# A change to a kernel

A Trainium2 kernel in raw Bass. Each change is traced through the code before it is run; then its result is given, and at the end why.

## The inputs

From the reference program:

~~~python
kernel_name = 'mk_vit_tower_d2_tok_img1024_r4_121459'
~~~

The reference program's inputs, by name, type and shape:

~~~text
x: float32 [16, 3, 96, 96]
L0_tok_W: float32 [256, 768]
L0_tok_b: float32 [256]
L0_tok_cls_token: float32 [1, 1, 256]
L0_tok_pos_enc: float32 [1, 37, 256]
L0_attn_w_up: float32 [1024, 256]
L0_attn_conv_w: float32 [512, 1, 4]
L0_attn_conv_b: float32 [512]
L0_attn_w_q: float32 [128, 4, 4]
L0_attn_w_k: float32 [128, 4, 4]
L0_attn_w_v: float32 [128, 4, 4]
L0_attn_w_ig: float32 [4, 1536]
L0_attn_b_ig: float32 [4]
L0_attn_w_fg: float32 [4, 1536]
L0_attn_b_fg: float32 [4]
L0_attn_ln_w: float32 [4, 128]
L0_attn_skip: float32 [512]
L0_attn_w_down: float32 [256, 512]
L0_ffn_router_w: float32 [256, 64]
L0_ffn_shared_gate_w: float32 [256, 128]
L0_ffn_shared_up_w: float32 [256, 128]
L0_ffn_shared_down_w: float32 [128, 256]
L0_ffn_expert_gate_k: float32 [64, 256, 128]
L0_ffn_expert_up_k: float32 [64, 256, 128]
L0_ffn_expert_down_k: float32 [64, 128, 256]
L1_attn_Wq: float32 [256, 256]
L1_attn_bq: float32 [256]
L1_attn_Wk: float32 [256, 256]
L1_attn_bk: float32 [256]
L1_attn_Wv: float32 [256, 256]
L1_attn_bv: float32 [256]
L1_attn_Wo: float32 [256, 256]
L1_ffn_w1: float32 [1024, 256]
L1_ffn_conv_w: float32 [1024, 1, 3]
L1_ffn_conv_b: float32 [1024]
L1_ffn_w2: float32 [256, 1024]
~~~

## The kernel

This version passes the check below. Parts that the changes do not touch are left out, as marked.

~~~python
from contextlib import ExitStack
import concourse.bass as bass
from concourse import mybir
F32 = mybir.dt.float32
F16 = mybir.dt.float16
BF16 = mybir.dt.bfloat16
ALU = mybir.AluOpType
ACT = mybir.ActivationFunctionType
AX = mybir.AxisListType.X
B, PATCHES, POS = 16, 36, 37
T = B * POS
HB = B // 2
HT = HB * POS
G, GT = B // 2, 2 * POS
D, DC = 256, 2
TOK_K = 6
INNER_C = 4
DH = 128
CONV = 4
E = 64
WE = 768
H1, HD1 = 16, 16
H1C = 8
SPILL = 64
PTW = 112
QH = 9
FC = 8
PARTS = ((0, 0), (0, 1), (1, 0))
TAP_ORDER, POOL_TAPS = (0, 2, 3, 1, 5, 6, 4, 7), (1, 4)
MAGIC = 1.5 * 2.0 ** 23
NEG = -1.0e30
QK_SCALE = float(DH) ** -0.5
COLS = {}
# ... lines 34 to 39 left out
NCOLS = _n
def vit_tower(nc: bass.Bass, patches, tok_w, pos, cols, w_up, blocks, blocks_t, w_gates, w_down,
              w_router, w_shared, w_experts, l1_w, rope, ffn_w1, ffn_w2, out):
    with ExitStack() as ctx:
        def sb(name, shape, dt=F32):
            return ctx.enter_context(nc.sbuf_tensor(name, shape, dt))
        def sem(name):
            return ctx.enter_context(nc.semaphore(name))
        bank = [ctx.enter_context(nc.psum_tensor(f"bank{i}", [128, 512], F32)) for i in range(8)]
# ... lines 49 to 58 left out
        ident = sb("ident", [128, 128])
        zero_w = sb("zero_w", [128, 128], F16)
        ident_h = sb("ident_h", [128, 128], F16)
        mean_w = sb("mean_w", [128, 128])
        ones = sb("ones", [128, 128])
# ... lines 64 to 66 left out
        causal = sb("causal", [GT, INNER_C, GT], BF16)
        restart_mul = sb("restart_mul", [INNER_C, B, POS])
        restart_add = sb("restart_add", [INNER_C, B, POS])
        magic_col = sb("magic_col", [128, 1])
        minus_magic = sb("minus_magic", [128, 1])
        eps_col = sb("eps_col", [128, 1])
        h = sb("h", [128, DC, T])
        xn = sb("xn", [128, DC, T])
        sq = sb("sq", [128, DC, T])
        rstd = sb("rstd", [128, T])
        root_warm = sb("root_warm", [128, 5])
        posb = sb("posb", [128, DC, POS])
        cls0 = sb("cls0", [128, DC])
        w1q = sb("w1q", [128, DC, 1024], BF16)
        w2q = sb("w2q", [128, FC, D], BF16)
        wabs = sb("wabs", [128, 2])
        wscale = sb("wscale", [128, 2])
        wmean = sb("wmean", [128, 2])
        arena = sb("arena", [128, 24064])
        where = [0]
        def take(n, start=None):
            if start is not None:
                where[0] = start
            a = where[0]
            where[0] += n
            assert where[0] <= 24064, where
            return arena[:, a:a + n]
# ... lines 94 to 100 left out
        EXPERTS_AT = where[0]
# ... lines 102 to 179 left out
        tsc = sb("tsc", [GT, 2, G])
        def col(name, i=0, rows=slice(0, 128)):
            a = COLS[name][0] + i
            return colp[rows, a:a + 1]
# ... lines 184 to 191 left out
        vec_step = sem("vec_step")
        act_step = sem("act_step")
        wscaled, wmean_done, wq_done = sem("wscaled"), sem("wmean_done"), sem("wq_done")
        wabs_done = sem("wabs_done")
        wmean_mm = sem("wmean_mm")
        bd_done = sem("bd_done")
        tok_mm = sem("tok_mm")
        h_ready = sem("h_ready")
        ln_mean, ln_cent, ln_sq = sem("ln_mean"), sem("ln_cent"), sem("ln_sq")
        ln_var, ln_std, xn_ready = sem("ln_var"), sem("ln_std"), sem("xn_ready")
        geff_mm, geff_done = sem("geff_mm"), sem("geff_done")
        up_mm, xm_done, zs_done = sem("up_mm"), sem("xm_done"), sem("zs_done")
        conv_first, conv_done, xc_ready = sem("conv_first"), sem("conv_done"), sem("xc_ready")
        qk_mm, qkhi_done, qklo_done = sem("qk_mm"), sem("qkhi_done"), sem("qklo_done")
        gates_mm, gts_done = sem("gates_mm"), sem("gts_done")
        v_mm, v_done, vlo_done = sem("v_mm"), sem("v_done"), sem("vlo_done")
        absf_done, lnf_done, arow_done = sem("absf_done"), sem("lnf_done"), sem("arow_done")
        hcoef_done, hnv_done = sem("hcoef_done"), sem("hnv_done")
        arow_in, mrow_in, gate_hi, gate_rest, gate_mid, mid_placed = (
# ... lines 211 to 216 left out
        skip_done, ht_mm, hst_done, down0_mm = sem("skip_done"), sem("ht_mm"), sem("hst_done"), sem("down0_mm")
# ... lines 218 to 232 left out
        pt_mm, pt_done, pv_mm, ot_done = sem("pt_mm"), sem("pt_done"), sem("pv_mm"), sem("ot_done")
        ott_mm, oT_done, wo_mm = sem("ott_mm"), sem("oT_done"), sem("wo_mm")
# ... lines 235 to 243 left out
        block = ctx.enter_context(nc.Block())
        def half(x, c, hf):
            return x[:, c, hf * HT:(hf + 1) * HT]
        def images(ap):
            return ap.rearrange("p (b t) -> p b t", t=POS)
        LOOPS = E // 4 - 1
        @block.sync
        def _(sp):
            for i in range(3):
                k = slice(2 * i, 2 * i + 2)
                sp.dma_start(tokw[:, k, :], tok_w[:, k, :]).then_inc(ld_patch[i], 16)
                sp.dma_start(patch_sb[:, k, :], patches[:, k, :]).then_inc(ld_patch[i], 16)
            sp.dma_start(posw[:, :, :], pos).then_inc(ld_first, 16)
            sp.dma_start(colp[:, :], cols).then_inc(ld_first, 16)
            for dst, src in ((blk[:, :, :], blocks), (blk_t[:, :, :], blocks_t), (wg[:, :, :], w_gates),
                             (wup[:, :, :], w_up), (wdn[:, :, :], w_down)):
                sp.dma_start(dst, src).then_inc(ld_attn, 16)
            sp.dma_start(wrt[:, :, :], w_router).then_inc(ld_ffn, 16)
            for s in range(2):
                sp.dma_start(stage[:, 2 * s:2 * s + 2, :], w_experts[:, 2 * s:2 * s + 2, :]).then_inc(ld_stage[s], 16)
            for dst, src in ((wraw1[:, :, :], ffn_w1), (l1w[:, :, :, :], l1_w), (ropew[:, :, :], rope)):
                sp.dma_start(dst, src).then_inc(ld_bit, 16)
            sp.wait_ge(up_mm, 16)
            sp.dma_start(wraw2, ffn_w2).then_inc(ld_bit, 16)
            sp.wait_ge(geff_mm, 1)
            sp.dma_start(shared_w, w_shared).then_inc(ld_ffn, 16)
            with sp.Fori(0, LOOPS) as it:
                for s in range(2):
                    sp.wait_ge(wlo_done, it * 4 + 2 * s + 3)
                    sp.dma_start(stage[:, 2 * s:2 * s + 2, :],
                                 w_experts[:, bass.ds(it * 4 + 4 + 2 * s, 2), :]).then_inc(ld_stage[s], 16)
            for hf in range(2):
                sp.wait_ge(h_ready, 16 + 2 * hf + 2)
                tok = slice(hf * HT, (hf + 1) * HT)
                sp.dma_start(out[:, :, tok], h[:, :, tok]).then_inc(stored, 16)
            sp.wait_ge(stored, 32)
        @block.gpsimd
        def _(pool):
            steps = [0]
            def link(ins):
                steps[0] += 1
                ins.then_inc(pool_step, 1)
                pool.wait_ge(pool_step, steps[0])
            def select(x, compare, fill, base, pattern, by, source=None):
                return pool.affine_select(out=x, in_=x if source is None else source, compare_op=compare, fill=fill,
                                          base=base, pattern=pattern, channel_multiplier=by)
# ... lines 290 to 335 left out
            def split_low(w, slot, n):
                pool.wait_ge(whi_done, n + 1)
                pool.tensor_tensor(wlo[:, slot, :], w, whi[:, slot, :], ALU.subtract).then_inc(wlo_done, 1)
            split_low(shared_w[:, :], 3, 0)
            for e in range(3):
# ... lines 341 to 346 left out
            for i in range(3):
                pool.wait_ge(l1hi_done, i + 1)
                at = slice(2 * i, 2 * i + 2)
                pool.tensor_tensor(l1lo[:, at], l1w[:, at, :, :], l1hi[:, at], ALU.subtract).then_inc(l1lo_done, 1)
            pool.wait_ge(xn_ready, 6)
            pool.memset(xd_flat[:, 4 * DC * T:4 * DC * T + SPILL], 0.0)
            pool.memset(qm_flat[:, 2 * DC * B * QH * POS:2 * DC * B * QH * POS + SPILL], 0.0)
# ... lines 354 to 368 left out
            U = 3 * POS
            for n in range(G):
                pool.wait_ge(p_high, n + 1)
                pool.tensor_tensor(ph[0:U, n % 2, :, 1, :], pr[0:U, n % 2, :, :], ph[0:U, n % 2, :, 0, :],
                                   ALU.subtract).then_inc(p_done, 1)
            for c in POOL_TAPS:
                pool.wait_ge(fconv_first, c + 1)
                for k in (0, 2):
                    to, of = (slice(1, POS), slice(0, POS - 1)) if k == 0 else (slice(0, POS - 1), slice(1, POS))
                    into, tap = images(h2[:, c, :])[:, :, to], images(tapped)[:, :, 0:POS - 1]
                    link(pool.tensor_scalar(tap, images(hid[:, c, :])[:, :, of], col("ffn_conv_w", 3 * c + k), None, ALU.mult))
                    ins = pool.tensor_tensor(into, into, tap, ALU.add)
                    if k == 0:
                        link(ins)
                ins.then_inc(fconv_pool, 1)
                pool.wait_ge(fconv_pool, POOL_TAPS.index(c) + 1)
        @block.tensor
        def _(pe):
            def layer_norm(n):
                for hf in range(2):
                    pe.wait_ge(h_ready, 4 * n + 2 * hf + 2)
                    for c in range(DC):
                        mm = pe.matmul(bank[4 + hf][:, 0:HT], mean_w[:, :], half(h, c, hf), start=c == 0, stop=c == DC - 1)
                    mm.then_inc(ln_mean, 1)
                for hf in range(2):
                    pe.wait_ge(ln_sq, 2 * n + hf + 1)
                    for c in range(DC):
                        mm = pe.matmul(bank[6 + hf][:, 0:HT], mean_w[:, :], half(sq, c, hf), start=c == 0, stop=c == DC - 1)
                    mm.then_inc(ln_var, 1)
            for i in range(3):
                pe.wait_ge(ld_patch[i], 32)
                for hf in range(2):
                    for m in range(DC):
                        for k in (2 * i, 2 * i + 1):
                            mm = pe.matmul(bank[2 * hf + m][:, 0:HB * PATCHES], tokw[:, k, m * 128:(m + 1) * 128],
                                           patch_sb[:, k, hf * HB * PATCHES:(hf + 1) * HB * PATCHES],
                                           start=k == 0, stop=k == TOK_K - 1)
                        if i == 2:
                            mm.then_inc(tok_mm, 1)
# ... lines 408 to 410 left out
            for n in range(16):
                hf, m = n // 8, (n % 8) // 2 + 4 * (n % 2)
                if n % 8 == 0:
                    pe.wait_ge(xn_ready, hf + 1)
                if n >= 4:
                    pe.wait_ge((xm_done, zs_done)[n % 2], n // 2 - 1)
# ... lines 417 to 440 left out
            for n in range(16):
# ... lines 442 to 445 left out
                pe.matmul(bank[n % 4][:, 0:HT], bd[:, 4 * kind + c, :], half(xc, c, hf),
                          start=True, stop=True).then_inc(qk_mm, 1)
            pe.wait_ge(geff_done, 1)
            pe.wait_ge(vlo_done, 8)
# ... lines 450 to 456 left out
            def scores(g):
# ... lines 458 to 469 left out
                if g == 0:
                    pe.wait_ge(wabs_done, 2)
                    pe.matmul(bank[7][:, 64:66], ones[:, :], wabs[:, :], start=True, stop=True).then_inc(wmean_mm, 1)
                    pe.wait_ge(arow_done, 2)
                    pe.wait_ge(mid_placed, 2)
# ... lines 475 to 478 left out
                pe.matmul(dst[:, 0:INNER_C * GT], ident_b[:, :], causal[:, :, :],
                          start=False, stop=True).then_inc(e_mm, 1)
            pe.wait_ge(consts, 2)
            scores(0)
# ... lines 483 to 513 left out
                                      ident[0:GT, 0:GT])
                mm.then_inc(ht_mm, 1)
            for hf in range(2):
                pe.wait_ge(hst_done, G // 2 * (hf + 1))
                for m in range(DC):
                    for k in range(INNER_C):
                        mm = pe.matmul(bank[(2, 3, 6, 7)[2 * hf + m]][:, 0:HT], wdn[:, k, m * 128:(m + 1) * 128], half(hst, k, hf),
                                       start=k == 0, stop=k == INNER_C - 1)
                    mm.then_inc(down0_mm, 1)
            layer_norm(1)
            pe.wait_ge(ld_ffn, 32)
            pe.wait_ge(xn_ready, 4)
            for g in range(G):
                for k in range(DC):
                    mm = pe.matmul(bank[7][0:GT, g * E:(g + 1) * E], xn[:, k, g * GT:(g + 1) * GT], wrt[:, k, :],
                                   start=k == 0, stop=k == DC - 1)
            mm.then_inc(route_mm, 1)
            def into_hidden(dst, slot, at, hf, done):
                n = 0
                for k in range(DC):
                    w_at = slice(at + k * 128, at + (k + 1) * 128)
                    for w, x in ((whi, xhi), (whi, xlo), (wlo, xhi)):
                        mm = pe.matmul(dst[:, 0:HT], w[:, slot, w_at], half(x, k, hf), start=n == 0, stop=n == 5)
                        n += 1
                mm.then_inc(done, 1)
            def down(slot, hf, n, last=False):
                pe.wait_ge(alo_done, n + 1)
                s = hf
                for m in range(DC):
                    w_at = slice(512 + m * 128, 512 + (m + 1) * 128)
                    for i, (w, x) in enumerate(((whi, ahi), (whi, alo), (wlo, ahi))):
                        mm = pe.matmul(bank[2 * hf + m][:, 0:HT], w[:, slot, w_at], x[:, s, :],
                                       start=False, stop=last and i == 2, skip_group_check=True)
                mm.then_inc(down_mm, 1)
# ... lines 548 to 562 left out
            pe.wait_ge(maskt_done, 1)
            def four_experts(it, last=False):
                r = 0
                for j in range(4):
# ... lines 567 to 621 left out
            U = 3 * POS
# ... lines 623 to 640 left out
            def turn(b):
                pe.wait_ge(p_done, b // 2 + 1)
                if b >= 2:
                    pe.wait_ge(pt_done, b - 1)
                for u in range(6):
                    mm = pe.transpose(bank[2 + b % 2][0:2 * POS, 56 * u:56 * (u + 1)].bitcast(F16)[:, 0:U],
                                      ph[0:U, (b // 2) % 2, (b % 2) * 6 + u, :, :].rearrange("p w t -> p (w t)"),
                                      ident_h[0:U, 0:U])
                mm.then_inc(pt_mm, 1)
            def outputs_back(hf):
                if hf == 0:
                    pe.wait_ge(v1lo_done, 8)
                else:
                    pe.wait_ge(pt_done, B)
                for c in range(DC):
                    for b in range(HB):
                        if c == 0:
                            pe.wait_ge(ot_done, hf * HB + b + 1)
                        mm = pe.transpose(bank[6 - 4 * hf + c][:, b * POS:(b + 1) * POS],
                                          otok[0:POS, hf * HB + b, c * 128:(c + 1) * 128], ident[0:POS, 0:POS])
                    mm.then_inc(ott_mm, 1)
            def project(hf, m):
                pe.wait_ge(oT_done, 2 * hf + 2)
                for k in range(DC):
                    mm = pe.matmul(bank[6 - 6 * hf + m][:, 0:HT], l1w[:, 5, k, m * 128:(m + 1) * 128], half(oT, k, hf),
                                   start=k == 0, stop=k == DC - 1)
                mm.then_inc(wo_mm, 1)
            att_scores(0)
            att_scores(1)
            pe.wait_ge(v1lo_done, 8)
            turn(0)
            for b in range(B):
# ... lines 673 to 682 left out
                    pe.wait_ge(ot_done, b - 1)
                for hh in range(H1):
                    c, q = hh // H1C, hh % H1C
                    at = (3 * c + q // 3) * PTW + q % 3 * POS
                    dst = bank[4 + b % 2][0:POS, hh * HD1:(hh + 1) * HD1]
                    feat = slice(hh * HD1, (hh + 1) * HD1)
                    pe.matmul(dst, pT[0:2 * POS, b % 2, at:at + POS], v1[0:2 * POS, 0, b, feat], start=True, stop=False)
                    mm = pe.matmul(dst, pT[0:POS, b % 2, at:at + POS], v1[0:POS, 1, b, feat], start=False, stop=True)
                mm.then_inc(pv_mm, 1)
                if b == HB:
                    outputs_back(0)
            outputs_back(1)
            for m in range(DC):
                project(1, m)
            layer_norm(3)
            def token_scales(n):
                pe.wait_ge(amax_done, n + 1)
                for g in range(G):
                    b = bank[(4, 5)[g // 4]]
                    mm = pe.transpose(b[0:GT, (g % 4) * 128:(g % 4 + 1) * 128], amax[:, g * GT:(g + 1) * GT], ident[:, :])
                mm.then_inc(amaxt_mm, 1)
                pe.wait_ge(tsc_done, n + 1)
                pe.transpose(bank[6][0:2 * G, 0:GT], tsc[:, :, :].rearrange("p a g -> p (a g)"),
                             ident[0:GT, 0:GT]).then_inc(tsct_mm, 1)
                for kind in range(2):
                    pe.wait_ge(tsct_done, 2 * n + kind + 1)
                    for hf in range(2):
                        pe.matmul(bank[4 + 2 * kind + hf][:, 0:HT], ones[0:2 * G, :],
                                  spread[:, kind, 4 * hf:4 * hf + 4, :].rearrange("p g t -> p (g t)"),
                                  start=True, stop=True).then_inc(bc_mm, 1)
            token_scales(0)
            pe.wait_ge(wq_done, 2)
# ... lines 715 to 735 left out
        @block.scalar
        def _(a):
            def layer_norm(n):
                a.activation(root_warm[:, n:n + 1], eps_col[:, :], ACT.Sqrt)
                for hf in range(2):
                    a.wait_ge(ln_cent, 2 * n + hf + 1)
                    a.activation(sq[:, :, hf * HT:(hf + 1) * HT], xn[:, :, hf * HT:(hf + 1) * HT], ACT.Square).then_inc(ln_sq, 1)
                for hf in range(2):
                    a.wait_ge(ln_var, 2 * n + hf + 1)
                    a.activation(rstd[:, hf * HT:(hf + 1) * HT], bank[6 + hf][:, 0:HT], ACT.Sqrt,
                                 bias=eps_col[:, :]).then_inc(ln_std, 1)
            a.wait_ge(consts, 1)
            layer_norm(0)
            for n in range(8):
                a.wait_ge(up_mm, 2 * n + 2)
                hf, c = n // 4, n % 4
                a.activation(half(zs, c, hf), bank[(2 * n + 1) % 4][:, 0:HT], ACT.Silu).then_inc(zs_done, 1)
            for c in range(INNER_C):
                a.wait_ge(xm_done, 5 + c)
                a.activation(cacc[:, c, :], xm[:, c, :], ACT.Identity, bias=col("conv_b", c),
# ... lines 756 to 763 left out
            for n in range(16):
# ... lines 765 to 767 left out
                if kind:
                    a.activation(k_hl[:, at:at + HT], bank[n % 4][:, 0:HT], ACT.Copy).then_inc(qkhi_done, 1)
                else:
                    a.activation(q_hl[:, at:at + HT], bank[n % 4][:, 0:HT], ACT.Copy, scale=QK_SCALE).then_inc(qkhi_done, 1)
            a.wait_ge(ld_bit, 64)
            for i, (raw, free) in enumerate(((wraw1, sq), (wraw2, xn))):
# ... lines 774 to 778 left out
            a.wait_ge(act_step, 1)
            a.activation(lf[:, 1, :], lf[:, 1, :], ACT.Ln, bias=ones[0:INNER_C, 0:1]).then_inc(lnf_done, 1)
            a.wait_ge(arow_in, 1)
            a.activation(a3[0:INNER_C, 0:T], arow[:, :], ACT.Copy).then_inc(gate_hi, 1)
# ... lines 783 to 792 left out
            def decay(g):
                a.wait_ge(e_mm, g + 1)
                if g >= 2:
                    a.wait_ge(c_done, g - 1)
                a.activation(dmat[:, g % 2, :, :], bank[2 + g % 2][0:GT, 0:INNER_C * GT], ACT.Exp).then_inc(d_done, 1)
            def weights_high(g):
                a.wait_ge(c_done, g + 1)
                if g >= 2:
                    a.wait_ge(hv_mm, g - 1)
                    a.wait_ge(c_split, g - 1)
                a.activation(c_hl[:, g % 2, 0, 0:INNER_C * GT], cmat[:, g % 2, :], ACT.Copy).then_inc(c_high, 1)
# ... lines 804 to 836 left out
            def split_high(slot, reads):
                a.activation(whi[:, slot, :], stage[:, slot, :], ACT.Copy).then_inc(whi_done, 1)
# ... lines 839 to 842 left out
            def silu(b, s, n):
                a.wait_ge(gate_mm, n + 1)
                a.activation(sg[:, s, :], b[:, 0:HT], ACT.Silu).then_inc(silu_done, 1)
# ... lines 846 to 894 left out
            U = 3 * POS
            def exps(n):
                a.wait_ge(sc_sub, n + 1)
                a.activation(pr[0:U, n % 2, :, :], pr[0:U, n % 2, :, :], ACT.Exp, scale=1.0 / 16.0).then_inc(sc_exp, 1)
            def outputs(b):
                a.wait_ge(pv_mm, b + 1)
                a.activation(otok[0:POS, b, :], bank[4 + b % 2][0:POS, 0:D], ACT.Copy).then_inc(ot_done, 1)
            def quotients_high(n):
                a.wait_ge(quot_done, n + 1)
                if n >= 2:
                    a.wait_ge(pt_mm, 2 * (n - 1))
                a.activation(ph[0:U, n % 2, :, 0, :], pr[0:U, n % 2, :, :], ACT.Copy).then_inc(p_high, 1)
            def outputs_back(hf):
                for c in range(DC):
                    a.wait_ge(ott_mm, 2 * hf + c + 1)
                    a.activation(half(oT, c, hf), bank[6 - 4 * hf + c][:, 0:HT], ACT.Identity, bias=col("bv", c)).then_inc(oT_done, 1)
# ... lines 911 to 930 left out
            layer_norm(3)
            a.wait_ge(xn_ready, 8)
            a.activation(habs[:, 1, :], xn[:, 1, :], ACT.Abs).then_inc(habs_done, 1)
            for s in range(FC + 2):
                if s < FC:
# ... lines 936 to 949 left out
            for i in range(3):
                hf, c = i // 2, i % 2 * 4
                block_of = h2[:, c:c + 4, hf * HT:(hf + 1) * HT]
                a.wait_ge(clipped, i + 1)
                a.activation(block_of, block_of, ACT.Identity, bias=magic_col[:, :]).then_inc(rounded, 1)
                a.wait_ge(rounded, i + 1)
                a.activation(h2q[:, c:c + 4, hf * HT:(hf + 1) * HT], block_of, ACT.Identity,
                             bias=minus_magic[:, :]).then_inc(h2q_done, 1)
        @block.vector
        def _(d):
            steps = [0]
            def link(ins):
                steps[0] += 1
                ins.then_inc(vec_step, 1)
                d.wait_ge(vec_step, steps[0])
            def magnitude(out, x):
                return d.scalar_tensor_tensor(out=out, in0=x, scalar=-1.0, in1=x, op0=ALU.mult, op1=ALU.max)
            def layer_norm(n):
                for hf in range(2):
                    tok = slice(hf * HT, (hf + 1) * HT)
                    d.wait_ge(h_ready, 4 * n + 2 * hf + 2)
                    d.wait_ge(ln_mean, 2 * n + hf + 1)
                    d.tensor_tensor(xn[:, :, tok], h[:, :, tok],
                                    bank[4 + hf][:, 0:HT].unsqueeze(1).broadcast_to([128, DC, HT]), ALU.subtract).then_inc(ln_cent, 1)
                for hf in range(2):
                    tok = slice(hf * HT, (hf + 1) * HT)
                    d.wait_ge(ln_std, 2 * n + hf + 1)
                    link(d.reciprocal(rstd[:, tok], rstd[:, tok]))
                    d.tensor_tensor(xn[:, :, tok], xn[:, :, tok],
                                    rstd[:, tok].unsqueeze(1).broadcast_to([128, DC, HT]), ALU.mult).then_inc(xn_ready, 1)
            def add_to_h(banks, done, first):
                for hf in range(2):
                    for m in range(DC):
                        d.wait_ge(done, first + 2 * hf + m + 1)
                        d.tensor_tensor(half(h, m, hf), half(h, m, hf), banks[2 * hf + m][:, 0:HT], ALU.add).then_inc(h_ready, 1)
            d.wait_ge(consts, 3)
            d.wait_ge(ld_first, 32)
            for m in range(DC):
                d.tensor_scalar(posb[:, m, :], posw[:, m, :], col("tok_b", m), None, ALU.add)
                link(d.tensor_tensor(cls0[:, m:m + 1], col("cls", m), posw[:, m, 0:1], ALU.add))
                d.tensor_copy(images(h[:, m, :])[:, :, 0:1], cls0[:, m:m + 1].unsqueeze(1).broadcast_to([128, B, 1]))
            for hf in range(2):
                for m in range(DC):
                    d.wait_ge(tok_mm, 2 * hf + m + 1)
                    d.tensor_tensor(images(half(h, m, hf))[:, :, 1:POS],
                                    bank[2 * hf + m][:, 0:HB * PATCHES].rearrange("p (b t) -> p b t", t=PATCHES),
                                    posb[:, m, 1:POS].unsqueeze(1).broadcast_to([128, HB, PATCHES]), ALU.add).then_inc(h_ready, 1)
            layer_norm(0)
            for n in range(8):
                hf, c = n // 4, n % 4
                d.wait_ge(up_mm, 2 * n + 1)
                d.tensor_copy(half(xm, c, hf), bank[(2 * n) % 4][:, 0:HT]).then_inc(xm_done, 1)
            d.wait_ge(geff_mm, 1)
            d.tensor_copy(geff[:, :, :].rearrange("p a b -> p (a b)"), bank[4][:, :]).then_inc(geff_done, 1)
            for c in range(INNER_C):
                d.wait_ge(conv_first, c + 1)
                for back in range(1, CONV):
# ... lines 1007 to 1013 left out
                for n in (2 * c, 2 * c + 1):
                    d.wait_ge(v_done, n + 1)
                    d.tensor_tensor(v[0:GT, 1, n, :], bank[5 + n % 3][0:GT, :], v[0:GT, 0, n, :], ALU.subtract).then_inc(vlo_done, 1)
            for n in range(16):
                c, hf, kind = n // 4, (n // 2) % 2, n % 2
                d.wait_ge(qkhi_done, n + 1)
                hi, lo = c * T + hf * HT, (INNER_C + c) * T + hf * HT
                if kind:
                    d.tensor_tensor(k_hl[:, lo:lo + HT], bank[n % 4][:, 0:HT], k_hl[:, hi:hi + HT], ALU.subtract).then_inc(qklo_done, 1)
                else:
                    d.scalar_tensor_tensor(out=q_hl[:, lo:lo + HT], in0=bank[n % 4][:, 0:HT], scalar=QK_SCALE,
                                           in1=q_hl[:, hi:hi + HT], op0=ALU.mult, op1=ALU.subtract).then_inc(qklo_done, 1)
            d.memset(k_hl[:, 2 * INNER_C * T:2 * INNER_C * T + SPILL], 0.0)
            for hf in range(2):
# ... lines 1028 to 1036 left out
            link(d.tensor_tensor_scan(lcum[:, :], restart_mul[:, :, :].rearrange("p b t -> p (b t)"), lf[:, 3, :], 0.0,
                                      ALU.mult, ALU.add))
            d.tensor_tensor(arow[:, :], gts[0:INNER_C, :], lcum[:, :], ALU.subtract).then_inc(arow_in, 1)
            d.wait_ge(arow_in, 1)
            d.tensor_tensor_scan(mrow[:, :], restart_add[:, :, :].rearrange("p b t -> p (b t)"), arow[:, :], NEG,
                                 ALU.add, ALU.max).then_inc(mrow_in, 1)
            d.wait_ge(gate_hi, 1)
            d.tensor_tensor(rrow[:, 0, :], arow[:, :], a3[0:INNER_C, 0:T], ALU.subtract).then_inc(gate_rest, 1)
            d.wait_ge(mrow_in, 1)
            d.wait_ge(gate_hi, 2)
# ... lines 1047 to 1056 left out
            def weights(g):
                d.wait_ge(d_done, g + 1)
                d.wait_ge(s_mm, g + 1)
                if g >= 2:
                    d.wait_ge(c_split, g - 1)
                d.tensor_tensor(cmat[:, g % 2, :], bank[g % 2][0:GT, 0:INNER_C * GT],
                                dmat[:, g % 2, :, :].rearrange("p c s -> p (c s)"), ALU.mult).then_inc(c_done, 1)
            def weights_low(g):
                d.wait_ge(c_done, g + 1)
                d.wait_ge(c_high, g + 1)
                high, low = (c_hl[:, g % 2, w, 0:INNER_C * GT] for w in range(2))
                d.tensor_tensor(low, cmat[:, g % 2, :], high, ALU.subtract).then_inc(c_split, 1)
            def aggregate(g):
                d.wait_ge(hstat_done, g + 1)
                for n in range(g * INNER_C, (g + 1) * INNER_C):
                    ins = d.bn_aggr(mv[:, n, :], stat[:, n, :])
                return ins
# ... lines 1074 to 1103 left out
            for g in range(G):
                n = g * INNER_C + c
                d.tensor_scalar(hraw[0:GT, g, c * DH:(c + 1) * DH], hraw[0:GT, g, c * DH:(c + 1) * DH],
                                mv[:, n, 0:1], tiny[:, 5, n:n + 1], ALU.subtract, ALU.mult).then_inc(hnv_done, 1)
            d.wait_ge(skip_done, INNER_C)
            for g in range(G):
                d.wait_ge(ht_mm, g + 1)
                tok = slice(g * GT, (g + 1) * GT)
                link(d.tensor_tensor(hst[:, :, tok], bank[g % 2][:, 0:INNER_C * GT].rearrange("p (c t) -> p c t", c=INNER_C),
                                     zs[:, :, tok], ALU.mult))
                d.tensor_tensor(hst[:, :, tok], hst[:, :, tok], xc[:, :, tok], ALU.add).then_inc(hst_done, 1)
            add_to_h(bank[2:4] + bank[6:8], down0_mm, 0)
            layer_norm(1)
            for hf in range(2):
                tok = slice(hf * HT, (hf + 1) * HT)
                d.wait_ge(xhi_done, hf + 1)
                d.tensor_tensor(xlo[:, :, tok], xn[:, :, tok], xhi[:, :, tok], ALU.subtract).then_inc(xlo_done, 1)
            d.wait_ge(aff_done, 1)
            for g in range(G):
                ins = d.max(top[:, g, :], aff[:, g, :])
            link(ins)
# ... lines 1125 to 1131 left out
            link(d.tensor_copy(mask_hl[:, :, 0:E], rest[:, :, :]))
            d.tensor_tensor(mask_hl[:, :, E:2 * E], rest[:, :, :], mask_hl[:, :, 0:E], ALU.subtract).then_inc(mask_done, 1)
            def hidden(up_bank, mask_bank, s, n):
                d.wait_ge(silu_done, n + 1)
# ... lines 1136 to 1146 left out
                d.wait_ge(ahi_done, n + 1)
                d.tensor_tensor(alo[:, s, :], act[:, s, :], ahi[:, s, :], ALU.subtract).then_inc(alo_done, 1)
            hidden(bank[5], None, 0, 0)
            hidden(bank[7], None, 1, 1)
# ... lines 1151 to 1153 left out
            def four_experts(it):
                for j in range(4):
                    for hf in range(2):
                        r = 3 * (2 * j + hf)
                        hidden(bank[4 + (r + 1) % 4], bank[4 + (r + 2) % 4], hf, it * 8 + (2 * j + hf + 2))
            with d.Fori(0, LOOPS) as it:
                four_experts(it)
            four_experts(LOOPS)
            for hf in range(2):
                d.wait_ge(down_mm, 2 * E + 1 + hf)
                for m in range(DC):
                    d.tensor_tensor(half(h, m, hf), half(h, m, hf), bank[2 * hf + m][:, 0:HT], ALU.add).then_inc(h_ready, 1)
            layer_norm(2)
            def low_part(n):
                qk, hf, m = n // 4, n // 2 % 2, n % 2
                hl = (q1_hl, k1_hl)[qk]
                d.wait_ge(rope_hi, n + 1)
                d.tensor_tensor(half(hl[:, 1], m, hf), rsum[:, n % 2, :], half(hl[:, 0], m, hf), ALU.subtract).then_inc(rope_done, 1)
            for hf in range(2):
                d.wait_ge(xdhi_done, hf + 1)
                im = slice(hf * HB, (hf + 1) * HB)
                d.tensor_tensor(xdup[:, 1, :, im, 0, :], xn[:, :, hf * HT:(hf + 1) * HT].rearrange("p c (b t) -> p c b t", t=POS),
                                xdup[:, 0, :, im, 0, :], ALU.subtract).then_inc(xdlo_done, 1)
            n = 0
            for qk in range(2):
# ... lines 1179 to 1196 left out
            def v1_low(n):
                d.wait_ge(v1hi_done, n + 1)
                d.tensor_tensor(v1[0:POS, 1, 2 * n:2 * n + 2, :], bank[4 + n % 4][0:POS, :].rearrange("p (b m) -> p b m", b=2),
                                v1[0:POS, 0, 2 * n:2 * n + 2, :], ALU.subtract).then_inc(v1lo_done, 1)
            for hh in range(4, H1C):
                v1_low(2 * hh - 8)
# ... lines 1203 to 1208 left out
            U = 3 * POS
            def scores_of(n):
                return bank[n % 2][0:U, 0:12 * POS].rearrange("p (n t) -> p n t", t=POS)
            def subtract_max(n):
                d.wait_ge(sc_mm, n + 1)
                link(d.tensor_reduce(smx[0:U, n % 2, 0, :], scores_of(n), AX, ALU.max))
                d.tensor_tensor(pr[0:U, n % 2, :, :], scores_of(n),
                                smx[0:U, n % 2, 0, :].unsqueeze(2).broadcast_to([U, 12, POS]), ALU.subtract).then_inc(sc_sub, 1)
            subtract_max(0)
            subtract_max(1)
            def quotients(n):
                d.wait_ge(sc_exp, n + 1)
                e = pr[0:U, n % 2, :, :]
                link(d.tensor_reduce(smx[0:U, n % 2, 1, :], e, AX, ALU.add))
                link(d.reciprocal(smx[0:U, n % 2, 2, :], smx[0:U, n % 2, 1, :]))
                d.tensor_tensor(e, e, smx[0:U, n % 2, 2, :].unsqueeze(2).broadcast_to([U, 12, POS]), ALU.mult).then_inc(quot_done, 1)
            quotients(0)
            for n in range(G):
                if n + 1 < G:
                    quotients(n + 1)
                if n + 2 < G:
                    d.wait_ge(p_done, n + 1)
                    subtract_max(n + 2)
            add_to_h(bank[6:8] + bank[0:2], wo_mm, 0)
            layer_norm(3)
            def token_scales(n):
                for i in range(2):
                    if i == 0:
                        d.wait_ge(amaxt_mm, n + 1)
                    ins = d.tensor_reduce(tmx[:, 4 * i:4 * i + 4], bank[4 + i][0:GT, :].rearrange("p (g f) -> p g f", g=4), AX, ALU.max)
                link(ins)
                link(d.tensor_scalar(tsc[:, 1, :], tmx[:, :], 1e-5, 1.0 / 127.0, ALU.max, ALU.mult))
                d.reciprocal(tsc[:, 0, :], tsc[:, 1, :]).then_inc(tsc_done, 1)
                d.wait_ge(tsct_mm, n + 1)
                for kind in range(2):
                    d.tensor_tensor(spread[:, kind, :, :], bank[6][0:2 * G, 0:GT].unsqueeze(1).broadcast_to([2 * G, G, GT]),
                                    ident[0:2 * G, kind * G:(kind + 1) * G].unsqueeze(2).broadcast_to([2 * G, G, GT]),
                                    ALU.mult).then_inc(tsct_done, 1)
            def inverse_scales(n):
                d.wait_ge(bc_mm, 4 * n + 4)
                for i in range(2):
                    ins = d.tensor_scalar(binv[:, i * HT:(i + 1) * HT], bank[6 + i][:, 0:HT], wmean[:, n:n + 1], None, ALU.mult)
                ins.then_inc(bc_done, 1)
            def quantize(dst, src, hf, done, by):
                n = src.shape[1]
                link(d.tensor_tensor(src, src, bank[4 + hf][:, 0:HT].unsqueeze(1).broadcast_to([128, n, HT]), ALU.mult))
                link(d.tensor_scalar(src, src, 127.0, -128.0, ALU.min, ALU.max))
                d.tensor_scalar(dst, src, MAGIC, MAGIC, ALU.add, ALU.subtract).then_inc(done, by)
            d.wait_ge(xn_ready, 8)
            link(magnitude(habs[:, 0, :], xn[:, 0, :]))
            d.wait_ge(habs_done, 1)
# ... lines 1260 to 1267 left out
            def outer_taps(c):
                d.wait_ge(fconv_first, c + 1)
                for k in (0, 2):
                    to, of = (slice(1, POS), slice(0, POS - 1)) if k == 0 else (slice(0, POS - 1), slice(1, POS))
                    into = images(h2[:, c, :])[:, :, to]
                    ins = d.scalar_tensor_tensor(out=into, in0=images(hid[:, c, :])[:, :, of],
                                                 scalar=col("ffn_conv_w", 3 * c + k), in1=into,
                                                 op0=ALU.mult, op1=ALU.add)
                    if k == 0:
                        link(ins)
                ins.then_inc(fconv_done, 1)
            def maximum(i):
                d.wait_ge(habs_done, i + 2)
                if i == 0:
                    link(d.tensor_copy(amax, habs[:, TAP_ORDER[0], :]))
                else:
                    ins = d.tensor_tensor(amax, amax, habs[:, TAP_ORDER[i], :], ALU.max)
                    if i < FC - 1:
                        link(ins)
                    else:
                        ins.then_inc(amax_done, 1)
# ... lines 1289 to 1319 left out
def _kmajor(w):
    k, m = w.shape
    return w.reshape(k // 128, 128, m).transpose(1, 0, 2)
def _columns(v):
    return v.reshape(-1, 128).T
def _rope_tables():
    import numpy as np
    freqs = np.float32(10000.0) ** (-np.arange(0, HD1, 2).astype(np.float32) / np.float32(HD1))
    ang = np.arange(POS, dtype=np.float32)[None, :] * freqs[:, None].astype(np.float32)
    f = (np.arange(128) % HD1) // 2
    sign = np.where(np.arange(128) % 2 == 0, -1.0, 1.0).astype(np.float32)[:, None]
    return np.stack([np.cos(ang)[f], np.sin(ang)[f] * sign], axis=1).astype(np.float32)
# ... lines 1332 to 1349 left out
    def expert(gate, up, down):
        n = gate.shape[0]
        rows = [w.reshape(n, 2, 128, 128).transpose(0, 2, 1, 3).reshape(n, 128, 256) for w in (gate, up)]
        return np.concatenate([*rows, down], axis=2)
# ... lines 1354 to 1364 left out
def kernel(**inputs):
    import numpy as np
    import concourse.bacc as bacc
    from concourse.bass_utils import run_bass_kernel_spmd
    nc = bacc.Bacc("TRN2", target_bir_lowering=False, num_devices=1)
    arrays = {k: np.ascontiguousarray(v) for k, v in _layouts({k: np.asarray(v) for k, v in inputs.items()}).items()}
    args = {k: nc.dram_tensor(k, v.shape, mybir.dt.from_np(v.dtype), kind="ExternalInput").ap() for k, v in arrays.items()}
    out = nc.dram_tensor("out", (128, DC, T), F32, kind="ExternalOutput").ap()
    vit_tower(nc, out=out, **args)
    r = run_bass_kernel_spmd(nc, [arrays], core_ids=[0])
    return r.results[0]["out"].transpose(2, 1, 0).reshape(B, POS, D)
~~~

## The check

Each version is built for the chip and then run in the instruction-level simulator with its race detector on. The run must end, and the outputs must be finite and agree with the reference within bounds. A version can fail by a data race, a semaphore race, a deadlock, NaN or inf, wrong values, a read of memory that it has not written, or a refusal by the build. The simulator fills memory that was never written with NaN and refuses most reads of bytes that still belong to an earlier tile. The race detector takes semaphore waits and drains, with what follows from them, as order. Queue order serves between TensorE's matmuls and transposes, except in the row-tile case below; on another engine it does not order a compute instruction's write after an earlier compute instruction's read, whatever the distance. It also counts as data races, when nothing orders them, two engines on one PSUM bank and 32-partition quadrant, reads included; two matmuls from different row tiles of one tiling mode into one bank and quadrant; and two Pool instructions in which different Q7 cores both read or both write the same 16 partitions, the cores being counted from each operand's start partition. A wait on an engine's compute instruction covers its earlier compute instructions. Most reads of SBUF or PSUM bytes last written under another tensor's name are refused, padding included.

## Change 1, to the kernel above

~~~diff
--- before.py
+++ after.py
@@ -73,7 +73,8 @@
         h = sb("h", [128, DC, T])
         xn = sb("xn", [128, DC, T])
         sq = sb("sq", [128, DC, T])
-        rstd = sb("rstd", [128, T])
+        var8 = sb("var8", [GT, 2, G])
+        rstd = sb("rstd", [GT, G, GT])
         root_warm = sb("root_warm", [128, 5])
         posb = sb("posb", [128, DC, POS])
         cls0 = sb("cls0", [128, DC])
@@ -198,6 +199,7 @@
         tok_mm = sem("tok_mm")
         h_ready = sem("h_ready")
         ln_mean, ln_cent, ln_sq = sem("ln_mean"), sem("ln_cent"), sem("ln_sq")
+        ln_diag, ln_rstd = sem("ln_diag"), sem("ln_rstd")
         ln_var, ln_std, xn_ready = sem("ln_var"), sem("ln_std"), sem("xn_ready")
         geff_mm, geff_done = sem("geff_mm"), sem("geff_done")
         up_mm, xm_done, zs_done = sem("up_mm"), sem("xm_done"), sem("zs_done")
@@ -384,17 +386,27 @@
                 pool.wait_ge(fconv_pool, POOL_TAPS.index(c) + 1)
         @block.tensor
         def _(pe):
-            def layer_norm(n):
-                for hf in range(2):
-                    pe.wait_ge(h_ready, 4 * n + 2 * hf + 2)
-                    for c in range(DC):
-                        mm = pe.matmul(bank[4 + hf][:, 0:HT], mean_w[:, :], half(h, c, hf), start=c == 0, stop=c == DC - 1)
-                    mm.then_inc(ln_mean, 1)
+            def mean(n, hf):
+                pe.wait_ge(h_ready, 4 * n + 2 * hf + 2)
+                for c in range(DC):
+                    mm = pe.matmul(bank[4 + hf][:, 0:HT], mean_w[:, :], half(h, c, hf), start=c == 0, stop=c == DC - 1)
+                mm.then_inc(ln_mean, 1)
+            def layer_norm(n, first=True):
+                if first:
+                    mean(n, 0)
+                mean(n, 1)
                 for hf in range(2):
                     pe.wait_ge(ln_sq, 2 * n + hf + 1)
-                    for c in range(DC):
-                        mm = pe.matmul(bank[6 + hf][:, 0:HT], mean_w[:, :], half(sq, c, hf), start=c == 0, stop=c == DC - 1)
+                    for g in range(4):
+                        at = (4 * hf + g) * GT
+                        for c in range(DC):
+                            mm = pe.matmul(bank[6 + hf][0:GT, g:g + 1], sq[:, c, at:at + GT], mean_w[:, 0:1],
+                                           start=c == 0, stop=c == DC - 1)
                     mm.then_inc(ln_var, 1)
+                for hf in range(2):
+                    pe.wait_ge(ln_diag, 2 * n + hf + 1)
+                    pe.matmul(bank[4 + hf][:, 0:HT], ones[0:GT, :], rstd[:, 4 * hf:4 * hf + 4, :].rearrange("p g t -> p (g t)"),
+                              start=True, stop=True).then_inc(ln_rstd, 1)
             for i in range(3):
                 pe.wait_ge(ld_patch[i], 32)
                 for hf in range(2):
@@ -520,7 +532,9 @@
                         mm = pe.matmul(bank[(2, 3, 6, 7)[2 * hf + m]][:, 0:HT], wdn[:, k, m * 128:(m + 1) * 128], half(hst, k, hf),
                                        start=k == 0, stop=k == INNER_C - 1)
                     mm.then_inc(down0_mm, 1)
-            layer_norm(1)
+                    if hf == 1 and m == 0:
+                        mean(1, 0)
+            layer_norm(1, first=False)
             pe.wait_ge(ld_ffn, 32)
             pe.wait_ge(xn_ready, 4)
             for g in range(G):
@@ -689,12 +703,14 @@
                     pe.matmul(dst, pT[0:2 * POS, b % 2, at:at + POS], v1[0:2 * POS, 0, b, feat], start=True, stop=False)
                     mm = pe.matmul(dst, pT[0:POS, b % 2, at:at + POS], v1[0:POS, 1, b, feat], start=False, stop=True)
                 mm.then_inc(pv_mm, 1)
+                if b == B - 1:
+                    mean(3, 0)
                 if b == HB:
                     outputs_back(0)
             outputs_back(1)
             for m in range(DC):
                 project(1, m)
-            layer_norm(3)
+            layer_norm(3, first=False)
             def token_scales(n):
                 pe.wait_ge(amax_done, n + 1)
                 for g in range(G):
@@ -742,8 +758,8 @@
                     a.activation(sq[:, :, hf * HT:(hf + 1) * HT], xn[:, :, hf * HT:(hf + 1) * HT], ACT.Square).then_inc(ln_sq, 1)
                 for hf in range(2):
                     a.wait_ge(ln_var, 2 * n + hf + 1)
-                    a.activation(rstd[:, hf * HT:(hf + 1) * HT], bank[6 + hf][:, 0:HT], ACT.Sqrt,
-                                 bias=eps_col[:, :]).then_inc(ln_std, 1)
+                    a.activation(var8[:, 0, 4 * hf:4 * hf + 4], bank[6 + hf][0:GT, 0:4], ACT.Sqrt,
+                                 bias=eps_col[0:GT, :]).then_inc(ln_std, 1)
             a.wait_ge(consts, 1)
             layer_norm(0)
             for n in range(8):
@@ -964,24 +980,32 @@
                 d.wait_ge(vec_step, steps[0])
             def magnitude(out, x):
                 return d.scalar_tensor_tensor(out=out, in0=x, scalar=-1.0, in1=x, op0=ALU.mult, op1=ALU.max)
+            def centre(n, hf):
+                tok = slice(hf * HT, (hf + 1) * HT)
+                d.wait_ge(h_ready, 4 * n + 2 * hf + 2)
+                d.wait_ge(ln_mean, 2 * n + hf + 1)
+                d.tensor_tensor(xn[:, :, tok], h[:, :, tok],
+                                bank[4 + hf][:, 0:HT].unsqueeze(1).broadcast_to([128, DC, HT]), ALU.subtract).then_inc(ln_cent, 1)
             def layer_norm(n):
+                centre(n, 1)
+                for hf in range(2):
+                    gs = slice(4 * hf, 4 * hf + 4)
+                    d.wait_ge(ln_std, 2 * n + hf + 1)
+                    link(d.reciprocal(var8[:, 1, gs], var8[:, 0, gs]))
+                    d.tensor_tensor(rstd[:, gs, :], ident[0:GT, 0:GT].unsqueeze(1).broadcast_to([GT, 4, GT]),
+                                    var8[:, 1, gs].unsqueeze(2).broadcast_to([GT, 4, GT]), ALU.mult).then_inc(ln_diag, 1)
                 for hf in range(2):
                     tok = slice(hf * HT, (hf + 1) * HT)
-                    d.wait_ge(h_ready, 4 * n + 2 * hf + 2)
-                    d.wait_ge(ln_mean, 2 * n + hf + 1)
-                    d.tensor_tensor(xn[:, :, tok], h[:, :, tok],
-                                    bank[4 + hf][:, 0:HT].unsqueeze(1).broadcast_to([128, DC, HT]), ALU.subtract).then_inc(ln_cent, 1)
-                for hf in range(2):
-                    tok = slice(hf * HT, (hf + 1) * HT)
-                    d.wait_ge(ln_std, 2 * n + hf + 1)
-                    link(d.reciprocal(rstd[:, tok], rstd[:, tok]))
+                    d.wait_ge(ln_rstd, 2 * n + hf + 1)
                     d.tensor_tensor(xn[:, :, tok], xn[:, :, tok],
-                                    rstd[:, tok].unsqueeze(1).broadcast_to([128, DC, HT]), ALU.mult).then_inc(xn_ready, 1)
-            def add_to_h(banks, done, first):
+                                    bank[4 + hf][:, 0:HT].unsqueeze(1).broadcast_to([128, DC, HT]), ALU.mult).then_inc(xn_ready, 1)
+            def add_to_h(n, banks, done):
                 for hf in range(2):
                     for m in range(DC):
-                        d.wait_ge(done, first + 2 * hf + m + 1)
+                        d.wait_ge(done, 2 * hf + m + 1)
                         d.tensor_tensor(half(h, m, hf), half(h, m, hf), banks[2 * hf + m][:, 0:HT], ALU.add).then_inc(h_ready, 1)
+                    if hf == 0:
+                        centre(n, 0)
             d.wait_ge(consts, 3)
             d.wait_ge(ld_first, 32)
             for m in range(DC):
@@ -994,6 +1018,8 @@
                     d.tensor_tensor(images(half(h, m, hf))[:, :, 1:POS],
                                     bank[2 * hf + m][:, 0:HB * PATCHES].rearrange("p (b t) -> p b t", t=PATCHES),
                                     posb[:, m, 1:POS].unsqueeze(1).broadcast_to([128, HB, PATCHES]), ALU.add).then_inc(h_ready, 1)
+                if hf == 0:
+                    centre(0, 0)
             layer_norm(0)
             for n in range(8):
                 hf, c = n // 4, n % 4
@@ -1112,7 +1138,7 @@
                 link(d.tensor_tensor(hst[:, :, tok], bank[g % 2][:, 0:INNER_C * GT].rearrange("p (c t) -> p c t", c=INNER_C),
                                      zs[:, :, tok], ALU.mult))
                 d.tensor_tensor(hst[:, :, tok], hst[:, :, tok], xc[:, :, tok], ALU.add).then_inc(hst_done, 1)
-            add_to_h(bank[2:4] + bank[6:8], down0_mm, 0)
+            add_to_h(1, bank[2:4] + bank[6:8], down0_mm)
             layer_norm(1)
             for hf in range(2):
                 tok = slice(hf * HT, (hf + 1) * HT)
@@ -1163,6 +1189,8 @@
                 d.wait_ge(down_mm, 2 * E + 1 + hf)
                 for m in range(DC):
                     d.tensor_tensor(half(h, m, hf), half(h, m, hf), bank[2 * hf + m][:, 0:HT], ALU.add).then_inc(h_ready, 1)
+                if hf == 0:
+                    centre(2, 0)
             layer_norm(2)
             def low_part(n):
                 qk, hf, m = n // 4, n // 2 % 2, n % 2
@@ -1229,7 +1257,7 @@
                 if n + 2 < G:
                     d.wait_ge(p_done, n + 1)
                     subtract_max(n + 2)
-            add_to_h(bank[6:8] + bank[0:2], wo_mm, 0)
+            add_to_h(3, bank[6:8] + bank[0:2], wo_mm)
             layer_norm(3)
             def token_scales(n):
                 for i in range(2):
~~~

### Trace

1. Hunks in order.
- Buffers: `var8` [74, 2, 8] is new, and `rstd` becomes [74, 8, 74].
- Semaphores: `ln_diag` and `ln_rstd` are new.
- PE layer norm: `mean(n, hf)` is split out, the variance goes to `bank[6 + hf][0:GT, g:g + 1]`, and a new matmul of `ones` with `rstd` goes to banks 4 and 5.
- PE call sites: `mean(1, 0)` moves inside the down0 loop, and `mean(3, 0)` moves into the `b` loop at `b == B - 1`.
- ACT: the Sqrt now writes `var8[:, 0, ...]`.
- DVE: `centre` is split out, a diagonal is built in `rstd`, and the last multiply reads banks 4 and 5.
- DVE call sites: `add_to_h` takes `n` and calls `centre(n, 0)` after half 0; norms 0 and 2 do likewise.

2. Sizes. GT = 74, G = 8, HT = 296 = 4*74. `rstd` takes 8*74*4 = 2368 bytes a partition, as `[128, 592]` did. `var8` adds 64 bytes, so growth is negligible.

3. Is the new arithmetic right? With `lhsT = sq[:, c, at:at + GT]` and `rhs = mean_w[:, 0:1]`, row t of column g sums the squares of token (4*hf+g)*74+t over both c. `rstd[p, g, t]` is `ident[p, t]` times `var8[p, 1, g]`. The matmul with `ones[0:GT, :]` sums over p and puts the reciprocal of token t on all 128 partitions, in the token order of `xn`. The values agree.

4. Could four accumulation groups in one bank spoil one another? Group g runs c = 0 then c = 1 and closes before g+1 starts. The Trainium skill's PSUM page says a first matmul clears the bits of the bank and quadrants, not the data, so the finished columns stay. That closes it.

5. Operands. The Sqrt reads PSUM [74, 4] with bias `eps_col[0:GT, :]`, also 74 rows. The DVE multiply of `ident` by `var8` has two SBUF inputs, both starting at partition 0. The final multiply has one PSUM input. All are legal. `ident` is now read on DVE, which stands behind `d.wait_ge(consts, 3)`; its writer is in the omitted Pool lines. `ones` reaches the new matmul through `ln_diag`, which DVE raises after that same wait.

6. Norm 0. DVE raises `h_ready` to 2, then `centre(0, 0)` waits for `ln_mean` 1. PE's `mean(0, 0)` waits for `h_ready` 2, so it supplies that. DVE then adds half 1, `h_ready` reaches 4, `mean(0, 1)` runs, and `centre(0, 1)` gets `ln_mean` 2. No cycle. The call itself lies in the omitted lines 408-410.

7. Reuse inside a norm. The matmul into bank 4 follows `ln_diag` 2n+1, raised on DVE after both centres have read banks 4 and 5. The final multiply follows `ln_rstd`. Writing `rstd` in norm n+1 follows DVE's own waits on `ln_rstd` 2n+1 and 2n+2, so the PE reads are over. `var8` runs along the chain ln_std, ln_diag, ln_rstd, xn_ready. Ordered throughout.

8. Norm 1. `mean(1, 0)` sits after hf = 1, m = 0 and waits for `h_ready` 6. That needs `down0_mm` 1 and 2, both issued. `centre(1, 0)` then needs `ln_mean` 3; DVE resumes with `down0_mm` 3 and 4, and PE issues the fourth after the mean. No deadlock. Could the variance overwrite banks 6 and 7 before DVE adds them? `mean(1, 1)` waits for `h_ready` 8 first, so both adds are complete. Bank 4 is written after `hst_done` 8, as before.

9. Norm 2. `centre(2, 0)` waits for `h_ready` 10 and `ln_mean` 5. PE's mean for half 0 waits for the same 10, and the DVE reads of the expert banks precede it in waits through `silu_done` and `alo_done`. The code of `four_experts` on PE is partly left out; the printed waits show no break.

10. Norm 3, counts. `mean(3, 0)` waits for `h_ready` 14, raised by the adds of half 0 after `wo_mm` 2. That comes from `project(0, m)`, which must be in the omitted lines 673-682, since only `project(1, m)` is printed elsewhere. `centre(3, 0)` then takes `ln_mean` 7 and half 1 takes `wo_mm` 3 and 4. The counts close without a cycle, given that placement.

11. Norm 3, bank 4. Who used it last? The value matmuls write `bank[4 + b % 2][0:POS, ...]`: b = 14 writes bank 4, b = 15 writes bank 5. ACT empties them in `outputs(b)`, reading `bank[4 + b % 2][0:POS, 0:D]` and raising `ot_done`. At b = 15 the printed wait is `pe.wait_ge(ot_done, b - 1)`, hence 14, which covers outputs(0) to outputs(13). `outputs(14)` is the fifteenth increment and is not covered. `mean(3, 0)` then writes `bank[4][:, 0:HT]`, all four quadrants, against the ACT read of partitions 0-36.

12. Does `h_ready` 14 bring that order instead? DVE's part before it waits on `sc_mm`, `sc_exp`, `p_done` up to 6, and `wo_mm` up to 2. The last goes back to `oT_done` 2 and, through `outputs_back(0)`, to `ot_done` 8. None reaches `ot_done` 15. Earlier, the mean stood after `outputs_back(1)`, whose `pe.wait_ge(ot_done, hf * HB + b + 1)` climbs to 16; the move puts the write ahead of that wait.

13. One other path remains. The pT copies raise `pt_done`; DVE's printed code has none and Pool cannot reach PSUM, so ACT makes them. PE presumably waits for the copy of 15 before pv of 15, in the omitted lines. That covers outputs(14) only if ACT issues outputs(14) before that copy. The ACT loop is left out (911-930), so this stays open. The two-slot `pT` and the two turn banks let the copy for b+1 go ahead before pv of b, which favours copy first and output after.

14. Forecast: the arithmetic, operands and counts hold. The fault expected first is the PE write of bank 4 in `mean(3, 0)` against ACT's read in `outputs(14)`, a PSUM bank conflict with no printed wait ordering it. The doubt is the unseen ACT order.

Verdict before the run: it fails with a data race (chance of passing: 24 in 100).

### Result

The version failed with a data race.

~~~text
PsumBankConflict: PSUM bank conflict (core 0): PE WRITE(bank4) and the earlier Activation READ(bank4) both use PSUM bank 4, partitions 0-31, and nothing orders them: the earlier instruction is Activation instruction #400 and engine PE is only synchronized with Activation instructions through #399.
Prior Instruction I-3423 : ACT Activation wait:S[pv_mm]>=15 out=[dt.float32@arena_set+3584:[[24064, 37], [1, 256]]] in=[dt.float32@bank4_set:[[512, 37], [1, 256]], 0, 1, 0] func=ActivationFunctionType.Copy  update:S[ot_done]++1
Current Instruction I-2720 :  PE Matmult wait:S[h_ready]>=14 out=[dt.float32@bank4_set:[[512, 128], [1, 296]]] in=[dt.float32@h_set:[[1184, 128], [1, 296]], dt.float32@mean_w_set:[[128, 128], [1, 128]]] start_tensor_calc=True stop_tensor_calc=False tile_size=(128, 128) tile_position=(0, 0) 
~~~

## Trying a fix

Step 11 found it: `mean(3, 0)` is the PE WRITE of bank 4 waiting on `h_ready` 14; `outputs(14)`, Activation #400, waits on `pv_mm` 15. PE is synchronized only through #399. The moved mean needs `ot_done` 15 at its new place.

~~~diff
--- before.py
+++ after.py
@@ -705,4 +705,5 @@
                 mm.then_inc(pv_mm, 1)
                 if b == B - 1:
+                    pe.wait_ge(ot_done, B - 1)
                     mean(3, 0)
                 if b == HB:
~~~

The fifteenth `ot_done` comes from `outputs(14)`, so its read of bank 4 ends before the mean writes. It needs `pv_mm` 15, already issued, and the message puts it directly after #399, which PE already knows complete, so a deadlock is unlikely. `outputs(15)` reads bank 5, and `mean(3, 1)` follows `outputs_back(1)` with its wait for 16. The remaining risk is a second fault in norm 3 or in left-out lines that this one hid. Chance of passing: 88 in 100.

The patched version passed the check.

The pass confirms that ordering `mean(3, 0)` after the fifteenth `ot_done` removes the reported conflict; the patched version was not run on a chip. The patch cures the fault and adds no more order than bank 4 needs. The mean keeps its place ahead of `outputs_back(1)` and gives up only its overlap with `outputs(14)`. Bank 5 needs no mending: `mean(3, 1)` already follows the wait for 16.

## Why change 1 failed

The deciding rule comes from the Trainium skill's PSUM page and the check: two engines on one bank and 32-partition quadrant need an order, a read included. Before the change the same matmuls into bank 4 stood after `outputs_back(1)`, whose waits protected them. That page reports a hardware error and wrong data if the accesses overlap, so a run on the chip could go wrong too; the failing version was not run there.

The trace in hindsight. The forecast was right. Steps 11 and 12 decided it and hold. Step 13 rested on left-out lines and kept open a path through the copy of 15; the message settles that doubt, since PE's known Activation order stops one instruction short of the read. Step 9 rested on the unseen part of `four_experts`, and step 10 on an unseen `project(0, m)`; the patched version keeps these, so the check found no fault there.

To carry over. When a matmul into a reused PSUM bank is moved earlier on PE, list the waits it now precedes and check that the remaining ones, with what follows from them, cover the last access by another engine to the bank and quadrants it writes, not merely an earlier trip of the double buffer.
